# A change to a kernel

A Trainium2 kernel in raw Bass. Each change is traced through the code before it is run; then its result is given, and at the end why.

## The inputs

From the reference program:

~~~python
kernel_name = 'mk_xattn_ffn_d1_seqx_r8_4426e5'
~~~

The reference program's inputs, by name, type and shape:

~~~text
x: float32 [64, 128, 128]
ctx_1024: float32 [64, 120, 128]
mask_BxS2_bf0: bool [64, 120]
L0_xattn_Wq: float32 [128, 128]
L0_xattn_bq: float32 [128]
L0_xattn_Wk: float32 [128, 128]
L0_xattn_bk: float32 [128]
L0_xattn_Wv: float32 [128, 128]
L0_xattn_bv: float32 [128]
L0_xattn_Wo: float32 [128, 128]
L0_xattn_bo: float32 [128]
L0_ffn_Wr: float32 [8, 128]
L0_ffn_W1: float32 [8, 128, 512]
L0_ffn_b1: float32 [8, 512]
L0_ffn_W2: float32 [8, 512, 128]
L0_ffn_b2: float32 [8, 128]
~~~

## The kernel

This version passes the check below. Parts that the changes do not touch are left out, as marked.

~~~python
from contextlib import ExitStack
import concourse.bass as bass
from concourse import mybir
F32 = mybir.dt.float32
F32R = mybir.dt.float32r
U32 = mybir.dt.uint32
I32 = mybir.dt.int32
BF16 = mybir.dt.bfloat16
ALU = mybir.AluOpType
ACT = mybir.ActivationFunctionType
AX = mybir.AxisListType
P = 128
MASKED = -float(2**100)
EPS = 1e-5
class At:
# ... lines 16 to 20 left out
    def count(self, each, more=0):
        return self.quad * (4 * each) + (self.phase * each + more)
# ... lines 23 to 26 left out
def moe_attention(nc, x, ctx, mask, maskT, Wq, bq, Wk, bk, Wv, bv, Wo, bo, Wr, W1, b12, W2, out):
    S, B, D = x.shape
    KL = ctx.shape[2]
    E, _, HID = W1.shape
    H, DH = 16, 8
    G, J = 4, 4
    R = 32
    MHI, BLO, BHI, MSK, USED = 24, 26, 27, 31, 28
    NCH = B // 2
    HC = HID // P
    TB = 512
    NTOK = B * S
    TN = TB // P
    NT = (2 * NTOK + E * (TB - 1)) // TB
    REGION = NTOK + TB
# ... lines 42 to 48 stand in the diff
    N2 = 2 * S
    K2 = 2 * KL
    KW = 256
    with ExitStack() as st:
        sb = lambda name, shape, dt=F32: st.enter_context(nc.sbuf_tensor(name, shape, dt))
        sem = lambda name: st.enter_context(nc.semaphore(name))
# ... lines 55 to 59 left out
        rows = [sb(f"rows{k}", [P, 2, 2, ROW]) for k in range(4)]
        ctxr = [sb(f"ctxr{k}", [P, KW]) for k in range(4)]
        xch, xcl = (sb(f"xcT{k}", [P, 2, N2 + KW], F32R) for k in "hl")
        xcTh, xcTl = ([x[:, k] for k in range(2)] for x in (xch, xcl))
        part = [sb(f"part{k}", [P, 2 * N2], F32R) for k in range(2)]
        qs = [sb(f"qs{k}", [P, 2, G, S], F32R) for k in range(2)]
        ks = [sb(f"ks{k}", [P, G, K2], F32R) for k in range(3)]
        qb = [sb(f"qb{k}", [P, 2, G, J, S], F32R) for k in range(2)]
        kb = [sb(f"kb{k}", [P, G, J, K2], F32R) for k in range(2)]
# ... lines 69 to 77 left out
        on = sb("on", [P, H, DH])
# ... lines 79 to 119 left out
        before = sb("before", [P, E], BF16)
        tri = sb("tri", [P, P], BF16)
        trif = sb("trif", [P, P])
        ones = sb("ones", [P, P], BF16)
        eidx = sb("eidx", [P, E])
        region = sb("region", [P, E])
# ... lines 126 to 130 left out
        zrows = sb("zrows", [P, TN, ROW])
        warm = sb("warm", [1, 1])
        thr = sb("thr", [1, E, NTOK // TB])
        over = sb("over", [1, E, NTOK // TB])
        fill = sb("fill", [1, E])
        cum = sb("cum", [1, E])
        gap = sb("gap", [1, E])
        tix = sb("tix", [1, NT, E])
        past = sb("past", [1, NT, E])
        jump = sb("jump", [1, NT, E + 1])
        tile_e = sb("tile_e", [1, NT])
        tile_r = sb("tile_r", [1, NT])
        tab_e = sb("tab_e", [1, NT], I32)
        tab_r = sb("tab_r", [1, NT], I32)
# ... lines 145 to 155 stand in the diff
        hid = sb("hid", [P, 2, HID])
        btile = [sb(f"btile{k}", [P, HC + 1]) for k in range(4)]
        idt = [sb(f"idt{k}", [P, TN], I32) for k in range(4)]
        sht = [sb(f"sht{k}", [P, TN]) for k in range(4)]
        flat = lambda t, spec: t[:].rearrange(f"{spec} -> p ({spec[2:]})")
        zeros = flat(pt_all[NP - 1], "p j q")
        kflat = [flat(kb[k], "p g j n") for k in range(2)]
        qflat = flat(qb[1], "p b g j q")
        wtile = [w.rearrange("p (k w n) -> p k w n", k=2, w=2) for w in
                 (kflat[0][:, 0:4 * HID], kflat[1][:, 0:4 * HID], qflat[:, 0:4 * HID], qflat[:, 4 * HID:8 * HID])]
        xTh, xTl = ([kflat[k][:, 4 * HID + i * TB:4 * HID + (i + 1) * TB] for k in range(2)] for i in range(2))
# ... lines 167 to 173 stand in the diff
        ybuf = flat(qb[1], "p b g j q").bitcast(F32).rearrange("p (k r d) -> p k r d", k=NY, r=2 * TN)
        yin = [ybuf[:, k] for k in range(NY)]
        bank = [st.enter_context(nc.psum_tensor(f"bank{k}", [P, 512], F32)) for k in range(8)]
        wide = bank[0:3]
        scores = bank[3:5]
        heads = bank[5]
        small = bank[6:8]
# ... lines 181 to 183 left out
        kb0_zero, kb1_zero, qb0_zero, qb1_zero = (
            sem(k) for k in ("kb0_zero", "kb1_zero", "qb0_zero", "qb1_zero"))
# ... lines 186 to 199 left out
        mx_done, nm_full, nm_split = sem("mx_done"), sem("nm_full"), sem("nm_split")
# ... lines 201 to 203 left out
        x2t_full, x2t_taken, rl_full, rl_taken = sem("x2t_full"), sem("x2t_taken"), sem("rl_full"), sem("rl_taken")
# ... lines 205 to 207 left out
        pos_full, pos_taken, before_done, placed_done, posf_done, pos_done, kept = (
            sem(k) for k in ("pos_full", "pos_taken", "before_done", "placed_done", "posf_done", "pos_done", "kept"))
# ... lines 210 to 212 left out
        cnt_full, tables, tail_done, early_full, early_read, early, led = (
            sem(k) for k in ("cnt_full", "tables", "tail_done", "early_full", "early_read", "early", "led"))
        x_tile, w_tile, b_tile, y_out = four("x_tile"), four("w_tile"), four("b_tile"), four("y_out")
        xt_full, xt_hi, xt_lo, id_done = (sem(k) for k in ("xt_full", "xt_hi", "xt_lo", "id_done"))
        h_full, h_hi, h_val, h_lo = sem("h_full"), sem("h_hi"), sem("h_val"), sem("h_lo")
        yt_full, yt_taken, yr_full, yr_taken = sem("yt_full"), sem("yt_taken"), sem("yr_full"), sem("yr_taken")
        y_in, fin_a, fin_b = [sem(f"y_in{k}") for k in range(4)], sem("fin_a"), sem("fin_b")
        xd = nc.dram_tensor("xd", (SPARE + TB, ROW), F32, kind="Internal").ap()
        yd = nc.dram_tensor("yd", (2 * NTOK, D), F32, kind="Internal").ap()
        wd = nc.dram_tensor("wd", (E, P, 4 * HID), F32R, kind="Internal").ap()
        maskd = nc.dram_tensor("maskd", (B, KL), F32R, kind="Internal").ap()
# ... lines 224 to 227 left out
        def x_rows(f):
            return xfirst[f.count(1)] if f.count(1) < HEAD else xrow[f.phase]
# ... lines 230 to 243 left out
        UNITS = (("TO0", -1), ("B0", 1), ("B1", 1), ("B2", 1), ("TX", 2), ("B3", 1), ("B4", 1), ("PO0", -1), ("TO1", -1), ("B5", 1), ("B6", 1), ("B7", 1), ("PO1", -1), ("XR", -2), ("RT", -3), ("M", 1), ("K0", 3), ("TH0", 0), ("LG", -2), ("K1", 3), ("Q0", 2), ("V", 2), ("Q1", 2), ("TH1", 0))
# ... lines 245 to 248 left out
        def drained(name, c):
            return {"XR": bank[6], "LG": bank[6], "RT": bank[7]}.get(name) if turn_of(name, c) >= NCH * len(UNITS) else None
        def bank_of(name, c):
            return drained(name, c) or pool[turn_of(name, c) % len(pool)]
        def emptied(name, c):
            kind = name.rstrip("0123456789")
            i = int(name[len(kind):] or 0)
# ... lines 256 to 262 stand in the diff
            while turn > -8 * len(UNITS):
                u, o = UNITS[turn % len(UNITS)]
                if live(turn // len(UNITS) + o) and bank_of(u, turn // len(UNITS) + o) is bank_of(name, c):
                    return emptied(u, turn // len(UNITS) + o)
                turn -= step
# ... lines 268 to 285 left out
        def _(sp):
# ... lines 287 to 294 left out
            for k, b in enumerate((bq, bk)):
                sp.dma_start(bqk[:, k, :], b.rearrange("(a n) -> a n", a=1).to_broadcast([P, D])).then_inc(bias_in, 16)
# ... lines 297 to 307 left out
            sp.dma_start(bob[:, :], bo.rearrange("(a n) -> a n", a=1).to_broadcast([P, D])).then_inc(w_in2, 16)
# ... lines 309 to 318 left out
            def copy_q(c, j):
                if not live(c):
                    return
                if j == 0:
# ... lines 323 to 325 left out
                    else:
                        sp.wait_ge((qb0_zero, qb1_zero)[c], 1)
                sp.dma_start(qb[c % 2][R * j:R * j + USED].rearrange("p b g j q -> p (b g) j q")[:, :, j, :].bitcast(F32),
                             qs[c % 2][R * j:R * j + USED].rearrange("p b g q -> p (b g) q").bitcast(F32)).then_inc(qblk[c % 2], 16)
            def copy_k(c, j):
                if not live(c):
                    return
                if j == 0:
# ... lines 334 to 338 left out
                    else:
                        sp.wait_ge(kb1_zero, 1)
                sp.dma_start(kb[c % 2][R * j:R * j + USED, :, j, :].bitcast(F32),
                             ks[c % 3][R * j:R * j + USED].bitcast(F32)).then_inc(kblk[c % 2], 16)
            def copy_mask(c):
# ... lines 344 to 347 left out
                else:
# ... lines 349 to 351 left out
                    else:
                        sp.wait_ge(kb1_zero, 1)
                sp.dma_start(kb[c % 2][MSK:MSK + 1].rearrange("a g j n -> a (g j) n").bitcast(F32),
                             maskd.bitcast(F32)[2 * c:2 * c + 2, :].rearrange("(a g b) k -> a g (b k)", a=1, g=1).to_broadcast([1, G * J, K2])).then_inc(mask_row[c % 2], 16)
            def copy_maxima(c):
                if not live(c):
                    return
                sp.wait_ge(nm_split, 2 * c + 2)
# ... lines 360 to 362 left out
            def save_weights(m):
                u = split_unit(m - 1)
                if u is not None:
                    sp.wait_ge(w_lower, u + 1)
                    sp.dma_start(wd[u // 4].rearrange("p (k w n) -> p k w n", k=2, w=2)[:, :, u // 2 % 2, u % 2 * HH:(u % 2 + 1) * HH].bitcast(F32),
                                 wsp[:, :, u % 2, :].bitcast(F32)).then_inc(wsave[u % 2], 16)
# ... lines 369 to 374 left out
            def slot(n):
                if n == 0:
                    sp.wait_ge(zrow_done, 2)
                    sp.dma_start(xd[SPARE:SPARE + TB, :].rearrange("(p n) w -> p n w", p=P), zrows[:, :, :]).then_inc(spare_done, 16)
# ... lines 379 to 396 left out
            def expert(t):
                return sp.value_load(tab_e[0:1, bass.ds(t.count(1), 1)], min_val=0, max_val=E - 1)
            def load_weights_of(f, e):
                sp.dma_start(wtile[f.phase].rearrange("p k w n -> p (k w n)").bitcast(F32),
                             wd.bitcast(F32)[bass.ds(e, 1)].rearrange("a p f -> (a p) f")).then_inc(w_tile[f.phase], 16)
            def load_biases(f, e):
                sp.dma_start(btile[f.phase][:, :], bsb[:, bass.ds(e, 1), :].rearrange("p a c -> p (a c)")).then_inc(b_tile[f.phase], 16)
            def load_rows(f):
                row = sp.value_load(tab_r[0:1, bass.ds(f.count(1), 1)], min_val=0, max_val=SPARE)
                sp.dma_start(x_rows(f), xd[bass.ds(row, TB), :].rearrange("(p n) w -> p n w", p=P)).then_inc(x_tile[f.phase], 16)
            def load_expert(f):
                e = expert(f)
                load_weights_of(f, e)
                load_biases(f, e)
# ... lines 411 to 423 stand in the diff
                    for k in range(4):
                        sp.wait_ge(scat[k], 64 * (CUT + 1) // 4)
# ... lines 426 to 444 stand in the diff
                    row = sp.value_load(tab_r[0:1, bass.ds(f.count(1), 1)], min_val=0, max_val=SPARE)
                    sp.wait_ge(xt_full, f.count(1, -3))
                    sp.wait_ge(id_done, f.count(1, -3))
                    sp.dma_start(x_rows(f), xd[bass.ds(row, TB), :].rearrange("(p n) w -> p n w", p=P)).then_inc(x_tile[f.phase], 16)
                    sp.wait_ge(yt_full, f.count(1, -3))
                    load_weights_of(f, e)
                    sp.wait_ge(yt_taken, f.count(1, -3))
                    load_biases(f, e)
# ... lines 453 to 456 left out
            def load_y(k, q):
                sp.dma_start(yin[k], yd.rearrange("(t r) d -> t r d", t=P)[:, bass.ds(q * 2 * TN, 2 * TN), :]).then_inc(y_in[k], 16)
# ... lines 459 to 465 left out
        def _(pool):
# ... lines 467 to 469 left out
            g.affine_select(out=ident[:, :], in_=ident[:, :], compare_op=ALU.not_equal, fill=1.0, base=0,
                            pattern=[[-1, P]], channel_multiplier=1).then_inc(ident_done, 1)
# ... lines 472 to 481 left out
            def fill():
                g.memset(trif[:, :], 1.0).then_inc(kept, 1)
                pool.wait_ge(kept, 1)
                g.affine_select(out=trif[:, :], in_=trif[:, :], compare_op=ALU.is_gt, fill=0.0, base=0,
                                pattern=[[1, P]], channel_multiplier=-1).then_inc(kept, 1)
                g.memset(zrows[:, :, :], 0.0).then_inc(zrow_done, 1)
                pool.wait_ge(zrow_done, 1)
                g.memset(zrows[:, :, D:D + 1].bitcast(I32), NOWHERE).then_inc(zrow_done, 1)
                for k in range(4):
                    g.memset(rows[k][:, :, :, D:ROW], 0.0).then_inc(kept, 1)
                g.iota(eidx[:, :], [[1, E]], base=0, channel_multiplier=0, allow_small_or_imprecise_dtypes=True).then_inc(kept, 1)
                g.iota(region[:, :], [[REGION, E]], base=0, channel_multiplier=0, allow_small_or_imprecise_dtypes=True).then_inc(kept, 1)
# ... lines 494 to 500 stand in the diff
                pool.wait_ge(lnx_done, c + 1)
                for b in range(2):
                    xb = xres[:, 2 * c + b:2 * c + b + 1, :]
                    last = g.tensor_tensor(xb, xb, bob[:, :].rearrange("p (a d) -> p a d", a=1), ALU.add)
                last.then_inc(xbo_done, 1)
# ... lines 506 to 511 left out
                if live(c) and n >= 0:
                    bias_chunk(c)
            def scatter(c, k):
                if not live(c):
                    return
                if k == 0:
# ... lines 518 to 525 stand in the diff
            def root(m):
                if -3 < m <= NCH:
                    pool.wait_ge(ln_chain, 7 * m + 24)
                    g.tensor_tensor(ys[0][:, :], ve[:, :], minus_half[:, :], ALU.pow).then_inc(root_done, 1)
            def upper_ctx(c):
# ... lines 531 to 537 left out
                g.tensor_scalar(xcTh[c % 2][:, N2:N2 + KW], ctxr[c % 4][:, :], 1.0, 0.0, ALU.mult, ALU.add).then_inc(hi_done, 1)
            def lower_ctx(c):
# ... lines 540 to 542 left out
                g.tensor_tensor(xcTl[c % 2][:, N2:N2 + KW], ctxr[c % 4][:, :], xcTh[c % 2][:, N2:N2 + KW], ALU.subtract).then_inc(hl_done, 1)
            def mask_pair(c):
# ... lines 545 to 550 left out
                g.tensor_scalar(mpair[c % 2][:, :], mcol[:, 2 * c:2 * c + 2], 1.0, 0.0, ALU.mult, ALU.add).then_inc(mcol_set, 1)
            def upper_weights(m):
                u = split_unit(m)
                if u is not None:
# ... lines 555 to 557 left out
                    g.tensor_scalar(wsp[:, 0, u % 2, :], hid[:, u % 2, 0:HH], 1.0, 0.0, ALU.mult, ALU.add).then_inc(w_upper, 1)
            def lower_weights(m):
                u = split_unit(m)
                if u is not None:
                    pool.wait_ge(w_upper, u + 1)
                    g.tensor_tensor(wsp[:, 1, u % 2, :], hid[:, u % 2, 0:HH], wsp[:, 0, u % 2, :], ALU.subtract).then_inc(w_lower, 1)
            def second_rows(c):
# ... lines 565 to 567 left out
                if c == 0:
                    pool.wait_ge(kept, 13)
# ... lines 570 to 572 left out
                g.tensor_scalar(rw[:, :, 1, 0:D], rw[:, :, 0, 0:D], 1.0, 0.0, ALU.mult, ALU.add).then_inc(rows2, 1)
                g.tensor_scalar(rw[:, :, :, D:D + 1].bitcast(I32).rearrange("p b k a -> p (b k a)"), idf[:, :], 1.0, 0.0, ALU.mult, ALU.add).then_inc(rows2, 1)
            def next_ids(c):
# ... lines 576 to 578 left out
                g.tensor_scalar(idf[:, :], idf[:, :], 1.0, 4.0, ALU.mult, ALU.add).then_inc(rows2, 1)
# ... lines 580 to 612 left out
            def keep_places(t, n, d):
                f = t + d
                pool.wait_ge(x_tile[f.phase], f.turns(16))
# ... lines 616 to 634 left out
        def _(dve):
            v = nc.vector
            chain = [0]
            def link(ins):
                chain[0] += 1
                ins.then_inc(dve_chain, 1)
                dve.wait_ge(dve_chain, chain[0])
            def put(ins):
                chain[0] += 1
                ins.then_inc(dve_chain, 1)
# ... lines 645 to 707 left out
                v.tensor_scalar(negm[c % 2][0:J * G * 2, :], bank_of("M", c)[0:J * G * 2, 0:S], -1.0, None, ALU.mult).then_inc(nm_split, 1)
# ... lines 709 to 712 left out
                v.scalar_tensor_tensor(negm[c % 2][J * G * 2:2 * J * G * 2, :], bank_of("M", c)[0:J * G * 2, 0:S], -1.0, negm[c % 2][0:J * G * 2, :],
                                       ALU.mult, ALU.subtract).then_inc(nm_split, 1)
# ... lines 715 to 740 left out
            def variance(m):
# ... lines 742 to 744 left out
                v.tensor_scalar(ve[:, :], mv[:, :, 1], EPS, None, ALU.add).then_inc(ln_chain, 1)
            def newton_square(m):
# ... lines 747 to 749 left out
                v.tensor_tensor(yy[:, :], ys[0][:, :], ys[0][:, :], ALU.mult).then_inc(ln_chain, 1)
            def newton_times(m):
# ... lines 752 to 754 left out
                v.scalar_tensor_tensor(vyy[:, :], yy[:, :], -0.5, ve[:, :], ALU.mult, ALU.mult).then_inc(ln_chain, 1)
            def newton_root(m):
# ... lines 757 to 763 left out
                v.scalar_tensor_tensor(ys[1][:, :], vyy[:, :], 1.5, ys[0][:, :], ALU.add, ALU.mult).then_inc(ln_chain, 1)
            def newton_shift(m):
# ... lines 766 to 768 left out
                v.scalar_tensor_tensor(shift[:, :], mv[:, :, 0], -1.0, ys[1][:, :], ALU.mult, ALU.mult).then_inc(ln_chain, 1)
# ... lines 770 to 777 left out
            def router_index(c):
# ... lines 779 to 784 left out
                last.then_inc(rl_taken, 1)
            def router_less(c):
# ... lines 787 to 791 left out
                v.tensor_tensor(topd[:], top[:], top[:, :, 0:1].to_broadcast([P, 2, E]), ALU.subtract).then_inc(top_sub, 1)
            def picks(c):
                if not live(c):
                    return
                dve.wait_ge(rl_taken, c + 1)
                v.tensor_copy(pick[:, :].rearrange("p (b k) -> p b k", b=2), tidx[:, :, 0:2]).then_inc(picked, 1)
            def router_sum(c):
# ... lines 799 to 801 left out
                v.tensor_reduce(tsum[:, :], tope[:], op=ALU.add, axis=AX.X).then_inc(summed, 1)
# ... lines 803 to 807 left out
            def one_hot(c):
# ... lines 809 to 813 left out
                for b in range(2):
                    last = v.tensor_tensor(hot[:, b], pick[:, 2 * b:2 * b + 2].rearrange("p (k a) -> p k a", a=1).to_broadcast([P, 2, E]),
                                           eidx[:].rearrange("p (a e) -> p a e", a=1).to_broadcast([P, 2, E]), ALU.is_equal)
                last.then_inc(hot_done, 1)
            def router_weights(c):
# ... lines 819 to 823 left out
                v.tensor_tensor(rows[c % 4][:, :, :, D + 1], tope[:, :, 0:2],
                                tinv[:].rearrange("p (b a) -> p b a", a=1).to_broadcast([P, 2, 2]),
                                ALU.mult).then_inc(routed, 1)
            def take_count(c):
# ... lines 828 to 832 left out
                v.tensor_tensor(taken[:], hot[:, :, 0, :], hot[:, :, 1, :], ALU.add).then_inc(counted, 1)
            def take_sum(c):
                if not live(c):
                    return
                dve.wait_ge(counted, c + 1)
                if c:
                    dve.wait_ge(before_done, c)
                v.tensor_tensor(taken2[:, :], taken[:, 0, :], taken[:, 1, :], ALU.add).then_inc(summed2, 1)
# ... lines 841 to 855 stand in the diff
                if not live(c):
                    return
                dve.wait_ge(pos_full, c + 1)
                v.tensor_tensor(place[:], bank_of("RT", c)[:, 0:2 * E].rearrange("p (b e) -> p b e", b=2),
                                region[:].rearrange("p (a e) -> p a e", a=1).to_broadcast([P, 2, E]), ALU.add).then_inc(pos_taken, 1)
                dve.wait_ge(summed2, c + 1)
                v.tensor_tensor(before[:, :], before[:, :], taken2[:, :], ALU.add).then_inc(before_done, 1)
                if c == CUT:
                    early_places()
            def places_of(c):
                if not live(c):
                    return
                dve.wait_ge(pos_taken, c + 1)
                for b in range(2):
                    last = v.tensor_tensor(placed[:, 2 * b:2 * b + 2, :], hot[:, b, :, :],
                                           place[:, b:b + 1, :].to_broadcast([P, 2, E]), ALU.mult)
                last.then_inc(placed_done, 1)
            def position(c):
                if not live(c):
                    return
                dve.wait_ge(placed_done, c + 1)
                v.tensor_reduce(posf[:, :], placed[:], op=ALU.add, axis=AX.X).then_inc(posf_done, 1)
            def position_int(c):
                if not live(c):
                    return
                dve.wait_ge(posf_done, c + 1)
                if c >= 4:
                    dve.wait_ge(scat[c % 4], 64 * (c // 4))
                v.tensor_copy(posi[c % 4][:, :], posf[:, :]).then_inc(pos_done, 1)
            v.memset(wst[1][:], 0.0).then_inc(wst_zero, 1)
            put(v.memset(mv[:], 1.0))
# ... lines 887 to 909 left out
            v.tensor_scalar(ve[:, :], mv[:, :, 1], EPS, None, ALU.add).then_inc(ln_chain, 1)
            dve.wait_ge(root_done, 1)
            v.tensor_tensor(yy[:, :], ys[0][:, :], ys[0][:, :], ALU.mult).then_inc(ln_chain, 1)
            dve.wait_ge(ln_chain, 4)
            v.scalar_tensor_tensor(vyy[:, :], yy[:, :], -0.5, ve[:, :], ALU.mult, ALU.mult).then_inc(ln_chain, 1)
            dve.wait_ge(ln_chain, 5)
            v.scalar_tensor_tensor(ys[1][:, :], vyy[:, :], 1.5, ys[0][:, :], ALU.add, ALU.mult).then_inc(ln_chain, 1)
            dve.wait_ge(ln_chain, 6)
            v.scalar_tensor_tensor(shift[:, :], mv[:, :, 0], -1.0, ys[1][:, :], ALU.mult, ALU.mult).then_inc(ln_chain, 1)
            dve.wait_ge(wst_hi, 1)
            v.tensor_tensor(wk3[1][:], wst[0][:], wk3[0][:], ALU.subtract).then_inc(prep, 1)
# ... lines 921 to 928 left out
            v.tensor_scalar(maskf[:, :], maskg[:, :], MASKED, None, ALU.mult).then_inc(mask_f, 1)
            settle()
            put(v.tensor_tensor(zqk[:, :], zq[:, :], bqk[:, 1, :], ALU.mult))
            v.tensor_scalar(mcol[:, :], mcol[:, :], MASKED * SCALE, None, ALU.mult).then_inc(mcol_done, 1)
            settle()
            v.tensor_reduce(zk[:, :], zqk[:].rearrange("p (h d) -> p h d", h=H), op=ALU.add, axis=AX.X).then_inc(z_done, 1)
            dve.wait_ge(wst_hi, 2)
            v.tensor_tensor(wq3[1][:], wst[1][:], wq3[0][:], ALU.subtract).then_inc(prep, 1)
            def second_weights():
                dve.wait_ge(kept, 13)
# ... lines 939 to 941 left out
            def output_bias():
                dve.wait_ge(w_in2, 32)
                dve.wait_ge(bo_done, 1)
                v.tensor_tensor(bob[:, :], heads[:, 64:192], bob[:, :], ALU.add).then_inc(bo_done, 1)
                settle()
            def lower_x(t):
                dve.wait_ge(xt_hi, t.count(1, 1))
                v.tensor_tensor(xTl[t.parity], bank[4][:, :], xTh[t.parity], ALU.subtract).then_inc(xt_lo, 1)
            def slot(n):
# ... lines 951 to 974 left out
                places(n - 3)
                statistics(n)
                places_of(n - 3)
                denominators(n, 0)
                position(n - 3)
                position_int(n - 3)
# ... lines 981 to 1002 left out
            router_inverse(NCH - 2)
            router_weights(NCH - 2)
            take_sum(NCH - 2)
            lower_x(At(0, 0))
            places(NCH - 2)
# ... lines 1008 to 1015 stand in the diff
            picks(NCH - 1)
            one_hot(NCH - 1)
            take_count(NCH - 1)
            take_sum(NCH - 1)
# ... lines 1020 to 1040 stand in the diff
                link(v.tensor_tensor(jump[:, :, 0:E], past[:], gap[:].rearrange("a (j e) -> a j e", j=1).to_broadcast([1, NT, E]), ALU.mult))
                link(v.tensor_reduce(tile_r[:, :], jump[:], op=ALU.add, axis=AX.X))
                v.tensor_scalar(tab_r[:, HEAD:NT], tile_r[:, HEAD:NT], lead_row[:, 0:1], float(SPARE), ALU.add, ALU.min).then_inc(tables, 1)
            def lower(t, c):
                dve.wait_ge(h_val, t.count(HC, c + 1))
                v.tensor_tensor(hhl[:, 1, c, :], hid[:, c % 2, :], hhl[:, 0, c, :], ALU.subtract).then_inc(h_lo, 1)
            def step(t, n):
# ... lines 1048 to 1060 stand in the diff
                        dve.wait_ge(yr_full, p.count(1, 1))
                        if after(n, -1, 2):
                            dve.wait_ge(y_out[(p + -2).phase], (p + -2).turns(64))
                        dve.wait_ge(id_done, p.count(1, 1))
                        v.tensor_tensor(yrow[p.parity][:], bank[6][:, :].rearrange("p (n d) -> p n d", n=TN),
                                        sht[p.phase][:].rearrange("p (n a) -> p n a", a=1).to_broadcast([P, TN, D]), ALU.mult).then_inc(yr_taken, 1)
                if has(n, 0):
                    dve.wait_ge(yt_full, t.count(1, 1))
                    if has(n, -1):
                        dve.wait_ge(yr_full, t.count(1))
                    dve.wait_ge(b_tile[t.phase], t.turns(16))
                    v.tensor_scalar(yT[:, :], ysum[t.parity][:, :], btile[t.phase][:, HC:HC + 1], None, ALU.add).then_inc(yt_taken, 1)
            tiles(step)
            def combine(k, it):
                q = it * NY + k
                dve.wait_ge(y_in[k], it * 16 + 16)
                for i, done in enumerate((fin_a, fin_b)):
                    if i:
                        dve.wait_ge(fin_a, q + 1)
                    xb = xres[:, bass.ds(q * TN, TN), :]
                    v.tensor_tensor(xb, yin[k].rearrange("p (b i) d -> p b i d", i=2)[:, :, i, :], xb, ALU.add).then_inc(done, 1)
# ... lines 1082 to 1085 left out
        def _(act):
            a = nc.scalar
            def clear(blocks, spec):
                dst = flat(blocks, spec).rearrange("p (a n) -> p a n", a=8)
                return dst, zeros[:, 0:dst.shape[2]].rearrange("p (a n) -> p a n", a=1).to_broadcast(list(dst.shape))
            act.dma_start(wst[0], Wk).then_inc(wk_in, 16)
            act.dma_start(wraw[:, 0, :], Wq).then_inc(wq_in, 16)
            act.wait_ge(consts, 2)
            dst, src = clear(kb[0], "p g j n")
# ... lines 1095 to 1100 stand in the diff
            for c in range(3):
                a.activation(wst[1][:].rearrange("p g j r -> p (g j) r")[:, :, 8 * c:8 * c + 8], zsrc, ACT.Copy).then_inc(wst_done, 1)
            a.activation(wst[1][:].rearrange("p g j r -> p (g j) r")[:, :, BLO:BHI + 1],
                         zk[:].rearrange("p (h d) -> p h d", d=1).to_broadcast([P, H, 2]), ACT.Copy).then_inc(wst_done, 1)
            act.wait_ge(wst_done, 4)
            a.activation(wq3[0][:], wst[1][:], ACT.Copy).then_inc(wst_hi, 1)
            def halve_q(c, i):
# ... lines 1108 to 1113 left out
                a.activation(part_of(f"Q{i}")[:, 0:2 * N2].rearrange("p (g n) -> p g n", g=2), bank_of(f"Q{i}", c)[:, 0:2 * N2].rearrange("p (g n) -> p g n", g=2),
                             ACT.Identity, bias=lift[0][:, 0:1], scale=rowsel[0][:, 0:1]).then_inc(qp_done, 1)
            def halve_k(c, i):
# ... lines 1117 to 1122 left out
                a.activation(part_of(f"K{i}")[:, 0:2 * KW].rearrange("p (g n) -> p g n", g=2)[:, :, 0:K2],
                             bank_of(f"K{i}", c)[:, 0:2 * KW].rearrange("p (g n) -> p g n", g=2)[:, :, 0:K2],
# ... lines 1125 to 1136 left out
            def take_heads(c, b):
# ... lines 1138 to 1142 left out
                a.activation(ots[b][:].rearrange("p g q -> p (g q)"), heads[:, :], ACT.Copy).then_inc(ot_taken, 1)
            def take_on(c, b):
# ... lines 1145 to 1149 left out
                a.activation(onT[:, :], bank_of(f"TO{b}", c)[:, 0:S], ACT.Copy).then_inc(ont_taken, 1)
            def take_values(c):
# ... lines 1152 to 1158 left out
                a.activation(vs[c % 2][:, :, :, 0:DH].rearrange("p b h d -> p (b h) d"),
                             bank_of("V", c)[0:KL, 0:2 * D].rearrange("p (b h d) -> p (b h) d", b=2, h=H), ACT.Copy).then_inc(v_taken, 1)
            def upper_norm(c):
# ... lines 1162 to 1168 left out
                a.activation(xcTh[c % 2][:, 0:N2], bank_of("TX", c)[:, 0:N2], ACT.Identity, bias=one[:, 0:1]).then_inc(hx_done, 1)
# ... lines 1170 to 1191 left out
            def take_rows(c):
# ... lines 1193 to 1197 left out
                a.activation(x2s[:, :], bank_of("XR", c)[:, 0:N2], ACT.Copy).then_inc(x2t_taken, 1)
# ... lines 1199 to 1205 left out
            def upper_x(t, n, d):
                f = t + d
                act.wait_ge(xt_full, f.count(1, 1))
                if after(n, d, 2):
                    act.wait_ge(h_full, f.count(HC, -HC))
                a.activation(xTh[f.parity], bank[4][:, :], ACT.Copy).then_inc(xt_hi, 1)
            first_norm(0)
            def slot(n):
                norm_x(n + 2)
# ... lines 1215 to 1220 stand in the diff
                exponential(n, 4)
                exponential(n, 5)
                take_on(n - 1, 1)
                norm_rows(n - 2)
                take_heads(n, 0)
                take_rows(n - 2)
                exponential(n, 6)
                exponential(n, 7)
                halve_k(n + 3, 0)
                take_heads(n, 1)
                halve_k(n + 3, 1)
                halve_q(n + 2, 0)
# ... lines 1233 to 1243 stand in the diff
            take_rows(NCH - 1)
            router_exp(NCH - 1)
            a.activation(warm[:, :], ident[0:1, 0:1], ACT.Gelu)
            def step(t, n):
                f = t + 1
                for c in range(HC):
                    if has(n, 1):
# ... lines 1251 to 1253 left out
                        act.wait_ge(h_full, f.count(HC, c + 1))
                        a.activation(hhl[:, 0, c, :], bank[c][:, :], ACT.Gelu, bias=bias).then_inc(h_hi, 1)
                        if c >= 2 or n != -1:
                            act.wait_ge(h_lo, f.count(HC, c - 1))
# ... lines 1258 to 1261 left out
            for q in range(NQ):
                act.wait_ge(fin_b, q + 1)
                act.dma_start(out[:, bass.ds(q * TN, TN), :],
                              xres[:, bass.ds(q * TN, TN), :]).then_inc(out_done, 16)
            act.wait_ge(out_done, 16 * NQ)
        @block.tensor
        def _(pe):
            t_ = nc.tensor
# ... lines 1270 to 1272 left out
            t_.matmul(heads[:, 0:D], mean_of[:, :], wraw[:, 0, :], start=True, stop=True).then_inc(z_full, 1)
            def output_bias():
                pe.wait_ge(w_in, 3 * 16)
                pe.wait_ge(w_in2, 32)
                t_.matmul(heads[:, 64:192], bvT[:, :], wraw[:, 3, :], start=True, stop=True).then_inc(bo_done, 1)
# ... lines 1278 to 1328 left out
            def turn_on(c, b):
# ... lines 1330 to 1333 left out
                t_.transpose(bank_of(f"TO{b}", c)[:, 0:S], on[:].rearrange("p h d -> p (h d)"), ident[:, :]).then_inc(ont_full, 1)
            def project_out(c, b):
# ... lines 1336 to 1339 left out
                t_.matmul(bank_of(f"PO{b}", c)[:, 0:D], onT[:, :], wraw[:, 3, :], start=True, stop=True).then_inc(wo_full, 1)
# ... lines 1341 to 1402 left out
            def rank(c):
# ... lines 1404 to 1406 left out
                if c:
                    pe.wait_ge(before_done, c)
# ... lines 1409 to 1416 left out
                if c == CUT:
                    pe.wait_ge(before_done, CUT + 1)
                    t_.matmul(bank_of("RT", c)[:, 2 * E:3 * E], ones[:, :], before[:, :], start=True, stop=True).then_inc(early_full, 1)
            def turn_maxima(c):
# ... lines 1421 to 1424 left out
                t_.transpose(bank_of("M", c)[0:J * G * 2, 0:S], mx[c % 2][:].rearrange("p b g j -> p (b g j)"), ident[:, :]).then_inc(nm_full, 1)
            def turn_x(t, n, d):
                f = t + d
                pe.wait_ge(x_tile[f.phase], f.turns(16))
                if not (n == -1 and d == 1):
                    pe.wait_ge(xt_lo, f.count(1))
# ... lines 1431 to 1433 left out
            def slot(n):
# ... lines 1435 to 1469 left out
                project_k(n + 3, 1)
                project_q(n + 2, 0)
                values(n + 2)
                project_q(n + 2, 1)
                turn_heads(n, 1)
# ... lines 1475 to 1483 stand in the diff
                t_.matmul(small[0][:, 0:E], ones[:, :], before[:, :], start=True, stop=True).then_inc(cnt_full, 1)
            pe.wait_ge(exp_done, 8 * NCH)
            turn_x(At(-1, 3), -1, 1)
            rank(NCH - 2)
            turn_rows(NCH - 1)
# ... lines 1489 to 1492 left out
            pe.wait_ge(rl_taken, NCH - 2)
            pe.wait_ge(pos_taken, NCH - 3)
            def step(t, n):
                for c in range(HC):
                    cs = slice(c * P, (c + 1) * P)
                    if has(n, 0):
                        w, y = wtile[t.phase], ysum[t.parity]
                        if c == 0:
                            if after(n, 0, 2):
                                pe.wait_ge(yt_taken, t.count(1, -1))
                        pe.wait_ge(h_hi, t.count(HC, c + 1))
                        t_.matmul(y[:, :], w[:, 0, 1, cs], hhl[:, 0, c, :], start=c == 0, stop=False)
                        t_.matmul(y[:, :], w[:, 1, 1, cs], hhl[:, 0, c, :], start=False, stop=False)
                        pe.wait_ge(h_lo, t.count(HC, c + 1))
                        last = t_.matmul(y[:, :], w[:, 0, 1, cs], hhl[:, 1, c, :], start=False, stop=c == HC - 1)
                        if c == HC - 1:
                            last.then_inc(yt_full, 1)
                    if has(n, 1):
                        f = t + 1
                        w, xh, xl = wtile[f.phase], xTh[f.parity], xTl[f.parity]
                        if c == 0:
                            pe.wait_ge(xt_lo, f.count(1, 1))
                            pe.wait_ge(w_tile[f.phase], f.turns(16))
                        if n != -1:
                            pe.wait_ge(h_val, t.count(HC, c + 1))
                        t_.matmul(bank[c][:, :], w[:, 0, 0, cs], xh, start=True, stop=False)
                        t_.matmul(bank[c][:, :], w[:, 0, 0, cs], xl, start=False, stop=False)
                        t_.matmul(bank[c][:, :], w[:, 1, 0, cs], xh, start=False, stop=True).then_inc(h_full, 1)
# ... lines 1521 to 1531 stand in the diff
                        pe.wait_ge(yt_taken, p.count(1, 1))
                        if n == 1:
                            pe.wait_ge(tables, 2)
                        else:
                            pe.wait_ge(yr_taken, p.count(1))
                        for j in range(TN):
                            last = t_.transpose(bank[6][:, j * P:(j + 1) * P], yT[:, j * P:(j + 1) * P], ident[:, :])
                        last.then_inc(yr_full, 1)
            tiles(step)
def laid_out(inputs):
    import numpy as np
    a = {name: np.asarray(value) for name, value in inputs.items()}
    E, HID, D = a['L0_ffn_W2'].shape
# ... lines 1545 to 1559 left out
def kernel(**inputs):
# ... lines 1561 to 1570 left out
    B, S, D = inputs["x"].shape
# ... lines 1572 to 1575 left out
~~~

## The check

Each version is built for the chip and then run in the instruction-level simulator with its race detector on. The run must end, and the outputs must be finite and agree with the reference within bounds. A version can fail by a data race, a semaphore race, a deadlock, NaN or inf, wrong values, a read of memory that it has not written, or a refusal by the build. The simulator fills memory that was never written with NaN and refuses most reads of bytes that still belong to an earlier tile. The race detector takes semaphore waits and drains, with what follows from them, as order. Queue order serves between TensorE's matmuls and transposes, except in the row-tile case below; on another engine it does not order a compute instruction's write after an earlier compute instruction's read, whatever the distance. It also counts as data races, when nothing orders them, two engines on one PSUM bank and 32-partition quadrant, reads included; two matmuls from different row tiles of one tiling mode into one bank and quadrant; and two Pool instructions in which different Q7 cores both read or both write the same 16 partitions, the cores being counted from each operand's start partition. A wait on an engine's compute instruction covers its earlier compute instructions. Most reads of SBUF or PSUM bytes last written under another tensor's name are refused, padding included.

## Change 1, to the kernel above

~~~diff
--- before.py
+++ after.py
@@ -42,7 +42,8 @@
     SPARE = E * REGION
     ROW = D + 4
     NOWHERE = 1 << 20
-    HEAD = 3
+    LEADS = 3
+    HEAD = 5
     CUT = NCH - 5
     NQ = B // TN
     SCALE = float(DH) ** -0.5
@@ -145,11 +146,13 @@
         tab_t = sb("tab_t", [1, E], I32)
         most = sb("most", [1, E])
         most_i = sb("most_i", [1, E], U32)
-        lead = sb("lead", [1, 1])
+        keyed = sb("keyed", [1, E])
+        lead = sb("lead", [1, 2])
         lead_at = sb("lead_at", [1, E + 1])
+        second_at = sb("second_at", [1, E])
         lead_step = sb("lead_step", [1, E])
         lead_row = sb("lead_row", [1, 1])
-        lead_ofs = sb("lead_ofs", [1, HEAD])
+        lead_ofs = sb("lead_ofs", [1, LEADS])
         rest = sb("rest", [1, E])
         bsb = sb("bsb", [P, E, HC + 1])
         wsp = sb("wsp", [P, 2, 2, HID // 2], F32R)
@@ -167,7 +170,7 @@
         hhl = flat(qb[0], "p b g j q").rearrange("p (k c t) -> p k c t", k=2, c=HC)
         xrow = [rows[k][:].rearrange("p a b w -> p (a b) w") for k in range(4)]
         xfirst = [w[:, 0:TN * ROW].bitcast(F32).rearrange("p (n w) -> p n w", n=TN) for w in
-                  (flat(xch, "p c n"), flat(xcl, "p c n"), flat(ks[2], "p g n"))]
+                  (flat(xch, "p c n"), flat(xcl, "p c n"), flat(ks[2], "p g n"), flat(wsp, "p a b h"), flat(ks[0], "p g n"))]
         yT = flat(ots[0], "p g q")
         yrow = [vs_all[0][:, k].rearrange("p h r -> p (h r)").rearrange("p (n d) -> p n d", n=TN) for k in range(2)]
         NY = 4
@@ -256,7 +259,7 @@
             return {"Q": (uq_done, 2 * c + i + 1), "K": (uk_done, 2 * c + i + 1), "B": (mx_done, 8 * c + i + 1),
                     "S": (exp_done, 8 * c + i + 1), "V": (v_taken, c + 1), "XR": (x2t_taken, c + 1), "TX": (tx_taken, c + 1),
                     "TH": (on_done, 2 * c + i + 1), "TO": (ont_taken, 2 * c + i + 1), "PO": (x1_done, 2 * c + i + 1),
-                    "M": (nm_split, 2 * c + 2), "LG": (rl_taken, c + 1), "RT": (early_read, 1) if c == CUT else (early, 1) if c == NCH - 2 else (pos_taken, c + 1)}[kind]
+                    "M": (nm_split, 2 * c + 2), "LG": (rl_taken, c + 1), "RT": (early_read, 1) if c == CUT else (pos_taken, c + 1)}[kind]
         def bank_free(name, c):
             step = 1 if drained(name, c) else len(pool)
             turn = turn_of(name, c) - step
@@ -411,13 +414,12 @@
             def clear_tails():
                 sp.wait_ge(early, 1)
                 for e in range(E):
-                    row = sp.value_load(tab_t[0:1, e:e + 1], min_val=0, max_val=SPARE - TB - 2 * P)
-                    sp.dma_start(xd[bass.ds(row, TB + 2 * P), :].rearrange("(p a n) w -> p a (n w)", p=P, a=3),
-                                 zrows[:, 0:2, :].rearrange("p (a n) w -> p a (n w)", a=1).to_broadcast([P, 3, 2 * ROW])).then_inc(tail_done, 16)
+                    row = sp.value_load(tab_t[0:1, e:e + 1], min_val=0, max_val=SPARE - TB)
+                    sp.dma_start(xd[bass.ds(row, TB), :].rearrange("(p n) w -> p n w", p=P), zrows[:, :, :]).then_inc(tail_done, 16)
             def step(t, n):
                 if n == -1:
                     start = [t + d for d in range(1, 5)]
-                    sp.wait_ge(led, 1)
+                    sp.wait_ge(led, 2)
                     sp.wait_ge(bq_full, 8 * NCH)
                     load_expert(start[0])
                     load_expert(start[1])
@@ -426,19 +428,29 @@
                     sp.wait_ge(q_full, 2 * NCH)
                     sp.wait_ge(k_full, 2 * NCH)
                     sp.wait_ge(b_full, 8 * NCH - 16)
-                    for f in start[:HEAD]:
+                    for f in start:
                         load_rows(f)
+                    sp.wait_ge(x_tile[0], 16)
+                    load_rows(t + HEAD)
                     sp.wait_ge(b_full, 8 * NCH)
                     load_expert(start[2])
+                    load_expert(start[3])
+                    return
+                if n == 0:
+                    f = t + 4
+                    e = expert(f)
+                    sp.wait_ge(yt_full, f.count(1, -3))
+                    load_weights_of(f, e)
+                    sp.wait_ge(yt_taken, f.count(1, -3))
+                    load_biases(f, e)
                     clear_tails()
+                    return
+                if n == HEAD - 4:
                     sp.wait_ge(tables, 2)
-                    load_expert(start[3])
                     sp.wait_ge(tail_done, 16 * E)
                     sp.wait_ge(spare_done, 16)
                     for k in range(4):
                         sp.wait_ge(scat[k], 64 * (NCH // 4))
-                    load_rows(start[3])
-                    return
                 if has(n, 4):
                     f = t + 4
                     e = expert(f)
@@ -494,7 +506,7 @@
                 g.iota(idf[:, :], [[2, 2], [1, 2]], base=0, channel_multiplier=2 * B, allow_small_or_imprecise_dtypes=True).then_inc(kept, 1)
                 g.iota(thr[:], [[0, E], [TB, NTOK // TB]], base=0, channel_multiplier=0, allow_small_or_imprecise_dtypes=True).then_inc(kept, 1)
                 g.iota(tix[:], [[1, NT], [0, E]], base=-HEAD, channel_multiplier=0, allow_small_or_imprecise_dtypes=True).then_inc(kept, 1)
-                g.iota(lead_ofs[:], [[TB, HEAD]], base=0, channel_multiplier=0, allow_small_or_imprecise_dtypes=True).then_inc(kept, 1)
+                g.iota(lead_ofs[:], [[TB, LEADS]], base=0, channel_multiplier=0, allow_small_or_imprecise_dtypes=True).then_inc(kept, 1)
                 g.iota(jump[:, :, E], [[TB, NT]], base=-HEAD * TB, channel_multiplier=0, allow_small_or_imprecise_dtypes=True).then_inc(kept, 1)
                 pool.wait_ge(kept, 13)
             def bias_chunk(c):
@@ -518,8 +530,6 @@
                     pool.wait_ge(pos_done, c + 1)
                     pool.wait_ge(routed, c + 1)
                     pool.wait_ge(rows2, 3 * c + 2)
-                    if c == NCH - 1:
-                        pool.wait_ge(tail_done, 16 * E)
                 g.indirect_dma_start(xd, bass.IndirectOffsetOnAxis(ap=posi[c % 4][:, k:k + 1], axis=0),
                                      rows[c % 4][:, k // 2, k % 2, :], None,
                                      bounds_check=SPARE - 1, oob_is_err=False).then_inc(scat[c % 4], 16)
@@ -841,15 +851,20 @@
             def early_places():
                 dve.wait_ge(early_full, 1)
                 counts = bank_of("RT", CUT)[0:1, 2 * E:3 * E]
-                link(v.max(most[:, :], counts))
-                v.max_index(most_i[:, :], most[:, :], counts).then_inc(early_read, 1)
+                v.scalar_tensor_tensor(keyed[:, :], counts, float(E), eidx[0:1, :], ALU.mult, ALU.add).then_inc(early_read, 1)
                 dve.wait_ge(early_read, 1)
-                link(v.tensor_copy(lead[:, :], most_i[:, 0:1]))
-                put(v.tensor_copy(tab_e[:, 0:HEAD], lead[:, 0:1].to_broadcast([1, HEAD])))
-                v.scalar_tensor_tensor(tab_r[:, 0:HEAD], lead[:, 0:1].to_broadcast([1, HEAD]), float(REGION), lead_ofs[:, :],
-                                       ALU.mult, ALU.add).then_inc(led, 1)
-                link(v.tensor_scalar(lead_at[:, 0:E], eidx[0:1, :], lead[:, 0:1], None, ALU.is_equal))
-                put(v.tensor_scalar(lead_row[:, :], lead_at[:, 0:1], float(HEAD * TB), None, ALU.mult))
+                link(v.max(most[:, :], keyed[:, :]))
+                link(v.max_index(most_i[:, :], most[:, :], keyed[:, :]))
+                link(v.tensor_copy(lead[:, :], most_i[:, 0:2]))
+                for k, tiles_of in enumerate((slice(0, LEADS), slice(LEADS, HEAD))):
+                    size = tiles_of.stop - tiles_of.start
+                    put(v.tensor_copy(tab_e[:, tiles_of], lead[:, k:k + 1].to_broadcast([1, size])))
+                    v.scalar_tensor_tensor(tab_r[:, tiles_of], lead[:, k:k + 1].to_broadcast([1, size]), float(REGION), lead_ofs[:, 0:size],
+                                           ALU.mult, ALU.add).then_inc(led, 1)
+                link(v.tensor_scalar(lead_at[:, 0:E], eidx[0:1, :], lead[:, 0:1], float(LEADS), ALU.is_equal, ALU.mult))
+                link(v.tensor_scalar(second_at[:, :], eidx[0:1, :], lead[:, 1:2], float(HEAD - LEADS), ALU.is_equal, ALU.mult))
+                link(v.tensor_tensor(lead_at[:, 0:E], lead_at[:, 0:E], second_at[:, :], ALU.add))
+                put(v.tensor_scalar(lead_row[:, :], lead_at[:, 0:1], float(TB), None, ALU.mult))
                 put(v.tensor_tensor(lead_step[:, :], lead_at[:, 1:E + 1], lead_at[:, 0:E], ALU.subtract))
                 settle()
             def places(c):
@@ -1008,8 +1023,6 @@
             places_of(NCH - 2)
             position(NCH - 2)
             position_int(NCH - 2)
-            dve.wait_ge(early_full, 2)
-            v.tensor_tensor(tab_t[:, :], bank_of("RT", NCH - 2)[0:1, 2 * E:3 * E], region[0:1, :], ALU.add).then_inc(early, 1)
             router_max(NCH - 1)
             router_less(NCH - 1)
             router_index(NCH - 1)
@@ -1020,21 +1033,18 @@
             router_sum(NCH - 1)
             router_inverse(NCH - 1)
             router_weights(NCH - 1)
-            places(NCH - 1)
-            places_of(NCH - 1)
-            position(NCH - 1)
-            position_int(NCH - 1)
             def make_fills():
                 dve.wait_ge(cnt_full, 1)
+                v.tensor_tensor(tab_t[:, :], small[0][0:1, 0:E], region[0:1, :], ALU.add).then_inc(early, 1)
                 link(v.tensor_tensor(over[:], small[0][0:1, 0:E].rearrange("a (e j) -> a e j", j=1).to_broadcast([1, E, NTOK // TB]), thr[:], ALU.is_gt))
                 link(v.tensor_reduce(fill[:, :], over[:], op=ALU.add, axis=AX.X))
-                link(v.scalar_tensor_tensor(rest[:, :], lead_at[:, 0:E], -float(HEAD), fill[:, :], ALU.mult, ALU.add))
+                link(v.tensor_tensor(rest[:, :], fill[:, :], lead_at[:, 0:E], ALU.subtract))
                 link(v.tensor_tensor_scan(cum[:, :], rest[:, :], rest[:, :], 0.0, ALU.add, ALU.max))
             def make_experts():
                 link(v.tensor_tensor(past[:], tix[:], cum[:].rearrange("a (j e) -> a j e", j=1).to_broadcast([1, NT, E]), ALU.is_ge))
                 put(v.tensor_scalar(gap[:, :], rest[:, :], -float(TB), float(REGION), ALU.mult, ALU.add))
                 link(v.tensor_reduce(tile_e[:, :], past[:], op=ALU.add, axis=AX.X))
-                put(v.scalar_tensor_tensor(gap[:, :], lead_step[:, :], float(HEAD * TB), gap[:, :], ALU.mult, ALU.add))
+                put(v.scalar_tensor_tensor(gap[:, :], lead_step[:, :], float(TB), gap[:, :], ALU.mult, ALU.add))
                 v.tensor_scalar(tab_e[:, HEAD:NT], tile_e[:, HEAD:NT], float(E - 1), None, ALU.min).then_inc(tables, 1)
             def make_rows():
                 settle()
@@ -1048,13 +1058,18 @@
                 for c in range(HC):
                     if has(n, 1):
                         lower(t + 1, c)
-                    if n == -1 and c == 0:
-                        make_fills()
-                    if n == -1 and c == 1:
-                        make_experts()
                     if c == 1 and has(n, 2):
                         lower_x(t + 2)
-                    if n == -1 and c == 2:
+                    if n == -1 and c == 1:
+                        places(NCH - 1)
+                        places_of(NCH - 1)
+                        position(NCH - 1)
+                        position_int(NCH - 1)
+                    if n == 0 and c == 0:
+                        make_fills()
+                    if n == 0 and c == 1:
+                        make_experts()
+                    if n == 0 and c == 2:
                         make_rows()
                     if c == 2 and has(n, -1):
                         p = t + -1
@@ -1095,6 +1110,8 @@
             act.dma_start(dst.bitcast(F32), src).then_inc(kb0_zero, 16)
             act.wait_ge(wk_in, 16)
             a.activation(wk3[0][:], wst[0], ACT.Copy).then_inc(wst_hi, 1)
+            a.activation(*clear(qb[0], "p b g j q"), ACT.Copy).then_inc(qb0_zero, 1)
+            a.activation(*clear(kb[1], "p g j n"), ACT.Copy).then_inc(kb1_zero, 1)
             act.wait_ge(wst_zero, 1)
             act.wait_ge(z_done, 1)
             zsrc = zq[:].rearrange("p (h d) -> p h d", h=H)
@@ -1215,6 +1232,8 @@
                 exponential(n, 0)
                 take_on(n - 1, 0)
                 upper_norm(n + 2)
+                if n == -1:
+                    a.activation(*clear(qb[1], "p b g j q"), ACT.Copy).then_inc(qb1_zero, 1)
                 exponential(n, 1)
                 exponential(n, 2)
                 exponential(n, 3)
@@ -1233,11 +1252,6 @@
                 take_values(n + 2)
                 router_exp(n - 2)
                 halve_q(n + 2, 1)
-                if n == -2:
-                    a.activation(*clear(qb[0], "p b g j q"), ACT.Copy).then_inc(qb0_zero, 1)
-                    a.activation(*clear(kb[1], "p g j n"), ACT.Copy).then_inc(kb1_zero, 1)
-                if n == -1:
-                    a.activation(*clear(qb[1], "p b g j q"), ACT.Copy).then_inc(qb1_zero, 1)
             slots(slot, NCH + 1)
             upper_x(At(-1, 3), -1, 1)
             norm_rows(NCH - 1)
@@ -1475,9 +1489,6 @@
                 if n == -1:
                     output_bias()
             slots(slot, NCH + 1)
-            def count_some():
-                pe.wait_ge(before_done, NCH - 1)
-                t_.matmul(bank_of("RT", NCH - 2)[:, 2 * E:3 * E], ones[:, :], before[:, :], start=True, stop=True).then_inc(early_full, 1)
             def count_all():
                 pe.wait_ge(before_done, NCH)
                 pe.wait_ge(rl_taken, NCH)
@@ -1521,11 +1532,10 @@
                     if c == 1 and has(n, 2):
                         turn_x(t, n, 2)
                     if c == 0 and n == -1:
-                        count_some()
                         logits(NCH - 1)
                     if c == 2 and n == -1:
                         rank(NCH - 1)
-                    if c == HC - 1 and n == -1:
+                    if c == 0 and n == 0:
                         count_all()
                     if c == 2 and has(n, -1):
                         p = t + -1
~~~

### Trace

1. The hunks in order.
 - Constants: `LEADS = 3`, `HEAD = 5`.
 - New SBUF `keyed`, `second_at`; `lead` is [1,2]; `lead_ofs` has LEADS columns.
 - `xfirst` gains views of `wsp` and `ks[0]`.
 - `emptied("RT")` loses its `early` case.
 - `clear_tails` writes TB rows per expert.
 - SP step: `led` 2, tiles 0 to 4 loaded early, new branches for n == 0 and n == 1.
 - `lead_ofs` iota is resized.
 - The last scatter loses its `tail_done` wait.
 - `early_places` finds two experts.
 - `tab_t` moves into `make_fills`; `places(NCH-1)` and its followers move into n = -1, c = 1; the `make_*` calls move to n = 0.
 - ACT clears of qb[0], kb[1] and qb[1] move earlier.
 - PE: `count_some` is gone, `count_all` moves to n = 0, c = 0.

2. Sizes. `ks[c % 3]` is used with `b_full` at 8*NCH-16 guarding ks[2]. That fits NCH = 32, where chunk 29 is the last in ks[2], 30 the last in ks[0]. With 128-row tokens, NTOK = 8192, and CUT = 27. HC must be 4, since banks 0 to 3 hold the hidden blocks, so HID = 512. A `wsp` row has 2*2*256 = 1024 words and a tile needs TN*ROW = 4*132 = 528. `ks[0]` has the shape of `ks[2]`, already used so. New SBUF is a few words.

3. `early_places`. `keyed = counts*8 + eidx` stays far below 2^24 and makes keys distinct. It has one PSUM input and one SBUF input, legal on VectorE. `early_read` is waited for before `v.max`. `max`, `max_index` and the copy to `lead` are each linked. For k = 0 the slice is 0:3, for k = 1 it is 3:5; each `scalar_tensor_tensor` increments `led`, reaching 2, and SP waits for 2. The preceding `put` copies to `tab_e` are earlier DVE instructions, so that wait covers them.

4. Table arithmetic. `lead_at` becomes 3 at the first expert and 2 at the second; the in-place add follows two links. `rest = fill - lead_at`, `gap = REGION - TB*rest + TB*lead_step`, `lead_row = TB*lead_at[0]`: the former factor HEAD is now inside `lead_at`. `tix` starts at -5 and `jump` at -5*TB, matching `[HEAD:NT]`. Could `rest` be negative? After 28 chunks 7168 tokens have two picks each, 1792 per expert on average, so the largest has at least 1536 rows; a second with under 1024 would need very uneven routing.

5. Rows read early. SP waits `scat[k]` at 64*28//4 = 448, which is 7 chunks of 64 in each phase, chunks 0 to 27. The first 1536 and 1024 rows of the two regions come from those chunks by step 4. Later scatters go to higher rows.

6. Tails. `tab_t` is now final count plus region start; at most `SPARE - TB`, so TB rows stay inside. Does dropping `tail_done` before the last scatter race? The old tail began at the count after chunk 30 and overlapped chunk 31's rows. The new one begins at the final count, above every scattered row. All consumers at n = 1 wait `tail_done` 16*E, `spare_done` and scat 512.

7. DVE and PE interleaving at n = -1. DVE does `lower(0,0)`, `lower(0,1)`, `lower_x(1)`, then `places(31)` waiting `pos_full` 32. PE gives that at c = 2 through `rank(31)`, which comes after `turn_x` of tile 1. PE has no `h_val` wait at n = -1. ACT at c = 3 needs `h_lo` 2, already given by `lower(0,1)`. Pool's last scatter needs `pos_done` 32, which follows. At n = 0 PE runs `count_all` at c = 0, waiting `before_done` 32; DVE `make_fills` waits `cnt_full`. SP waits `early` after `yt_taken` 1, and DVE issues that increment at the end of n = 0, after the tables. No cycle appears.

8. Bank 6: `count_all` writes it at n = 0, DVE reads it, and the next writer is the n = 1 transpose behind `tables` 2. Bank 7 holds RT(31), read by `places(31)`. `count_all`'s wait formerly preceded every y matmul. Now PE's first y matmul at n = 0, c = 0 waits only `h_hi`, with `h_lo` from before `places`. If `ysum[0]` were bank 7 this would race; if `ysum[1]` is, its first write at n = 1 follows `count_all`. The definition of `ysum` is left out, so no finding rests on it. Removing `early` for RT(30) is sound: `pos_taken` 31 is now its only read.

9. `load_rows(start[3])` into `wsp`. Its last readers are the `wsave` DMAs. The same SP queue has just issued `load_expert(start[0])`, reading `wd`; the wait for those saves is in lines left out, and any wait ordering `wd` also completes the reads of `wsp`. The Pool writes precede via `w_lower`.

10. `load_rows(t + HEAD)` is tile 4 into `ks[0]`, with `b_full` only at 8*NCH-16, covering chunk 29. Are chunk 30's reads of ks[0] ordered? `bq_full` 8*NCH covers the block copies and the B units. The 448 wait on `scat[3]` needs chunk 27's scatter, thus `pos_done` 28. DVE issues `position_int(27)` in slot 30 after `denominators(30, 0)`, which by its name and place takes the turned heads of chunk 30, the TH0 unit on PE. ACT's `take_heads(n, 0)` comes after `exponential(n, 5)`, and score 7, needing only two score banks, can be issued once exponential 5 is done. Score 7 standing before TH0 on PE would close the access; those PE lines are left out.

11. Semaphore x_tile[0]: tiles 0 and 4 share it. `sp.wait_ge(x_tile[0], 16)` lies between, so a wait for 16 is met only by tile 0's DMA. Tile 8 at n = 4 waits `xt_full` 5 and `id_done` 5. Tile 5 at n = 1 goes to rows[1] after all scatters. Tile 4's weights wait `yt_full` 1, its biases `yt_taken` 1. Experts 2 and 3 both go to qb[1], behind `b_full` 8*NCH.

12. Moved ACT clears. `zeros` is read after `consts` 2, and no exponential has yet written it at either new place. The qb[1] clear at n = -1 still precedes exponentials of slot 0. Whether `wst[0]` is a view of a cleared buffer is in a line left out; nothing printed suggests it.

13. Weighing: arithmetic, table order, tail rows and waits close on printed lines. The riskiest new access is tile 4's DMA into `ks[0]`, closed most plausibly by `sp.wait_ge(scat[k], 64 * (CUT + 1) // 4)` through `denominators(30, 0)`. Should something fail, a data race there or on bank 7 would come first. The forecast is a pass.

Verdict before the run: it passes the check (chance of passing: 69 in 100).

### Result

The version passed the check.

## Why change 1 passed

A near version failed with a semaphore race:

~~~text
SemaphoreRace: PE (I-17623) waits for semaphore $215 x_tile0 >= 16, which can be met by SP (I-955) (incremented it to 16) and also by SP (I-1011) (incremented it to 32): on hardware the wait may pass after either.
~~~

From that version to this one:

~~~diff
--- before.py
+++ after.py
@@ -431,4 +431,5 @@
                     for f in start:
                         load_rows(f)
+                    sp.wait_ge(x_tile[0], 16)
                     load_rows(t + HEAD)
                     sp.wait_ge(b_full, 8 * NCH)
~~~

The easiest place to break is the semaphore shared by tiles 0 and 4. `load_rows(f)` increments `x_tile[f.phase]` by 16, and there are four phases. With `HEAD = 5` and five `xfirst` buffers, both loads are issued in the `n == -1` branch. Tile 0's consumer, `pe.wait_ge(x_tile[f.phase], f.turns(16))`, waits for 16.

In the near version nothing separated the two loads. Its message names a PE wait on `x_tile0 >= 16` that either SP increment can meet: the one to 16 or the one to 32. These are likely tile 0's and tile 4's DMAs. The one differing line, `sp.wait_ge(x_tile[0], 16)`, makes SP hold `load_rows(t + HEAD)` until tile 0's rows have landed, so 16 has one source and tile 4's wait is for 32.

The deciding rule comes from the message. The Trainium skill's DMA page gives the chip's reason: up to 16 engines finish independently, so increments of two DMAs in flight on one semaphore can mix, and a wait can pass before the first has fully landed. In the old kernel the start loaded only tiles 0 to 3, in distinct phases, and tile 4 waited for `xt_full` at 1, after tile 0 had been consumed. A chip run of either version: not run.

The trace in hindsight. The forecast was right. Step 11 decided it, naming the shared `x_tile[0]` and the wait between the loads, though step 13 ranked the `ks[0]` access as riskier. Step 4 is false in "would need very uneven routing": a token picks two distinct experts, so one expert holds at most 7168 of 14336 picks, and the other seven share at least 7168. The second therefore has at least 1024 rows, whatever the routing. Steps 8, 9, 10 and 12 rested partly on left-out lines: the `ysum` banks, the `wsave` waits, the readers of `ks[0]`, and the places of `wst[0]` and `zeros`. The pass settles those doubts for the simulator only.

To carry over. When a prefetch is deepened past the number of rotating semaphores, look for two DMAs in flight on the same semaphore and for a wait on the first one's full count before the second is issued.
